# A change to a kernel

A Trainium2 kernel in Tile for eight cores. Each change is traced through the code before it is run; then its result is given, and at the end why.

## The inputs

From the reference program:

~~~python
kernel_name = 'mk_flamingo_gated_d1_seqx_r2_40905b'
~~~

The reference program's inputs, by name, type and shape, before any split over the cores:

~~~text
x: bfloat16 [4, 2048, 512]
ctx_1024: bfloat16 [4, 154, 512]
g_xattn: bfloat16 [1]
g_ffn: bfloat16 [1]
L0_xattn_Wq: bfloat16 [512, 512]
L0_xattn_Wk: bfloat16 [512, 512]
L0_xattn_Wv: bfloat16 [512, 512]
L0_xattn_Wo: bfloat16 [512, 512]
L0_ffn_W_r: bfloat16 [512, 512]
L0_ffn_W_k: bfloat16 [512, 512]
L0_ffn_W_v: bfloat16 [512, 512]
L0_ffn_mu_r: bfloat16 [512]
L0_ffn_mu_k: bfloat16 [512]
~~~

## The kernel

This version passes the check below. Lines that stand in the diff are not repeated here, as marked.

~~~python
# ... lines 1 to 4 stand in the diff
from concourse.kernels.custom_comms.operand import get_peer_info
F = mybir.ActivationFunctionType
A = mybir.AluOpType
BF = mybir.dt.bfloat16
F32 = mybir.dt.float32
PE = mybir.EngineType.PE
ACT = mybir.EngineType.Activation
DVE = mybir.EngineType.DVE
POOL = mybir.EngineType.Pool
SP = mybir.EngineType.SP
T = 1024
D = 512
CTX = 154
REM = CTX - 128
H = 16
SCALE = 32 ** -0.5
# ... lines 21 to 26 stand in the diff
        "ctx_1024": (("core_a", "core_b"), None, None),
    }
def kernel(tc, ins, outs):
    nc = tc.nc
    out = outs[0][:, :, :].rearrange("b (h i p) d -> p (b h) i d", h=2, p=128)
    with (
        tc.sbuf_pool(name="const", bufs=1) as cp,
        tc.sbuf_pool(name="work", bufs=2) as wp,
        tc.psum_pool(name="psB", bufs=4) as pb,
    ):
        ctx_a = cp.tile([128, D], BF, name="ctx_a")
        ctx_b = cp.tile([REM, D], BF, name="ctx_b")
        x = cp.tile([128, 8, D], BF, name="x")
        xin = ins["x"][0, :, :].rearrange("(i p) d -> p i d", p=128)
        def wt_load(key, name):
            w = cp.tile([128, 4, D], BF, name=name)
            nc.sync.dma_start_transpose(out=w[:], in_=ins[key][:, :])
            return w
        mu_b = cp.tile([128, 2, 4], BF, name="mu_b")
        g_b = cp.tile([128, 2], BF, name="g_b")
        nc.scalar.dma_start(out=x[:, 4:6, :], in_=xin[:, 4:6, :])
        nc.sync.dma_start(out=ctx_a[:], in_=ins["ctx_1024"][0, 0:128, :])
        nc.sync.dma_start(out=ctx_b[:], in_=ins["ctx_1024"][0, 128:CTX, :])
        nc.scalar.dma_start(out=x[:, 6:8, :], in_=xin[:, 6:8, :])
        with nc.allow_non_contiguous_dma(reason="small vectors"):
            nc.sync.dma_start(out=g_b[:, 0:1], in_=ins["g_xattn"][:].unsqueeze(0).to_broadcast([128, 1]))
            nc.sync.dma_start(out=g_b[:, 1:2], in_=ins["g_ffn"][:].unsqueeze(0).to_broadcast([128, 1]))
            wq_t = wt_load("L0_xattn_Wq", "wq_t")
            wk_t = wt_load("L0_xattn_Wk", "wk_t")
            nc.sync.dma_start(out=x[:, 0:4, :], in_=xin[:, 0:4, :])
            wv_t = wt_load("L0_xattn_Wv", "wv_t")
            wo_t = wt_load("L0_xattn_Wo", "wo_t")
            nc.sync.dma_start(out=mu_b[:, 0, :], in_=ins["L0_ffn_mu_r"][:].rearrange("(a p) -> p a", p=128))
            nc.sync.dma_start(out=mu_b[:, 1, :], in_=ins["L0_ffn_mu_k"][:].rearrange("(a p) -> p a", p=128))
        fk_t = wt_load("L0_ffn_W_k", "fk_t")
        fr_t = wt_load("L0_ffn_W_r", "fr_t")
        fv_t = wt_load("L0_ffn_W_v", "fv_t")
        ident = cp.tile([128, 128], BF, name="ident")
        masks.make_identity(nc, ident[:])
        ctx_t = cp.tile([128, 4, CTX], BF, name="ctx_t")
        ctx_r = cp.tile([128, 4, 128], BF, name="ctx_r")
        kz = cp.tile([128, H, 128], BF, name="kz")
        kb = cp.tile([128, 4, 128], BF, name="kb")
        vm = cp.tile([128, H, 33], BF, name="vm")
        vr = cp.tile([128, 4, 4, 33], BF, name="vr")
        ones = cp.tile([128, 128], BF, name="ones")
        diag = cp.tile([128, 128], BF, name="diag")
        heads = cp.tile([128, 4], BF, name="heads")
        mhalf = cp.tile([128, 2], F32, name="mhalf")
        nc.vector.memset(mhalf[:], -0.5)
        escale = cp.tile([128, 1], F32, name="escale")
        unsafe = cp.tile([128, 1], F32, name="unsafe")
        unsafes = cp.tile([128, 8, 1], F32, name="unsafes")
        flag = cp.tile([128, 1], mybir.dt.int32, name="flag")
        mu1 = cp.tile([128, 2, 4, 256], BF, name="mu1")
        tg = cp.tile([128, 2], F32, name="tg")
        tgh = cp.tile([128, 1], F32, name="tgh")
        nc.gpsimd.memset(kz[:], 0.0)
        nc.gpsimd.memset(kb[:], 0.0)
        nc.gpsimd.memset(vm[:, :, 32:33], 1.0)
        nc.gpsimd.memset(vr[:], 0.0)
        nc.vector.memset(ctx_r[:], 0.0)
        nc.vector.memset(ones[:], 1.0)
        nc.vector.memset(diag[:], 0.0)
        nc.vector.memset(heads[:], 0.0)
        for i in range(4):
            nc.gpsimd.memset(vr[32 * i : 32 * i + REM, :, i, 32:33], 1.0)
            nc.vector.memset(diag[32 * i : 32 * i + 32, 32 * i : 32 * i + 32], 1.0)
            nc.vector.memset(heads[32 * i : 32 * i + 32, i : i + 1], 1.0)
        kzv = kz[:].rearrange("p (g i) k -> p g i k", i=4)
        kt = cp.tile([128, 4, CTX], BF, name="kt")
        def context():
            pt = pb.tile([128, 4, 128], BF, name="tr", tag="B")
            for c in range(4):
                nc.tensor.transpose(pt[:, c, :], ctx_a[:, c * 128 : c * 128 + 128], ident[:])
            nc.scalar.copy(ctx_t[:, :, 0:128], pt[:])
            pt = pb.tile([128, 4, 32], BF, name="tr", tag="B")
            for c in range(4):
                nc.tensor.transpose(pt[:, c, 0:REM], ctx_b[:, c * 128 : c * 128 + 128], ident[0:REM, 0:REM])
            nc.scalar.copy(ctx_t[:, :, 128:CTX], pt[:, :, 0:REM])
        def keys():
            kp = pa.tile([128, 4, 256], F32, name="kp", tag="A")
            for g in range(4):
                for c in range(4):
                    nc.tensor.matmul(kp[:, g, 0:CTX], lhsT=wk_t[:, c, g * 128 : g * 128 + 128], rhs=ctx_t[:, c, :], start=(c == 0), stop=(c == 3))
            nc.scalar.copy(kt[:], kp[:, :, 0:CTX])
            yield
            for i in range(4):
                s = slice(32 * i, 32 * i + 32)
                nc.vector.tensor_copy(kzv[s, :, i, :], kt[s, :, 0:128])
                nc.gpsimd.tensor_copy(kb[s, :, 32 * i : 32 * i + REM], kt[s, :, 128:CTX])
        def score_bound():
            gp = pb.tile([128, 4, 128], F32, name="gp", tag="B")
            for g in range(4):
                for c in range(4):
                    w = wq_t[:, c, g * 128 : g * 128 + 128]
                    nc.tensor.matmul(gp[:, g, :], lhsT=w, rhs=w, start=(c == 0), stop=(c == 3))
            gram = cp.tile([128, 4, 128], BF, name="gram")
            nc.vector.tensor_tensor(gram[:], gp[:], diag[:].unsqueeze(1).to_broadcast([128, 4, 128]), op=A.mult)
            yield
            u = pa.tile([128, 4, 256], F32, name="u", tag="A")
            for g in range(4):
                nc.tensor.matmul(u[:, g, 0:CTX], lhsT=gram[:, g, :], rhs=kt[:, g, :], start=True, stop=True)
            p = cp.tile([128, 4, CTX], BF, name="gk")
            nc.vector.tensor_tensor(p[:], u[:, :, 0:CTX], kt[:], op=A.mult)
            yield
            kn = pb.tile([128, 2, 4, 4], F32, name="kn", tag="B")
            for g in range(4):
                for j, k in enumerate((0, CTX - 128)):
                    nc.tensor.matmul(kn[:, j, g, :], lhsT=p[:, g, k : k + 128], rhs=heads[:], start=True, stop=True)
            top = cp.tile([128, 1], F32, name="top")
            nc.vector.reduce_max(top[:], kn[:].rearrange("p a b c -> p (a b c)"), axis=mybir.AxisListType.X)
            bad = cp.tile([128, 1], BF, name="bad")
            nc.vector.tensor_scalar(bad[:], top[:], LIMIT * LIMIT / 16.0, None, op0=A.is_gt)
            yield
            cnt = pb.tile([128, 1], F32, name="cnt", tag="B")
# ... lines 143 to 165 stand in the diff
        rstd = cp.tile([128, 2, 8], F32, name="rstd")
        def ln_stats(w, i, src):
            nc.vector.bn_stats(stat[:, w, i, :], src)
            nc.vector.bn_aggr(mv[:, w, i, :], stat[:, w, i, :])
        def ln_rstd(w, i, n):
            nc.vector.tensor_scalar(ve[:, w, i : i + n], mv[:, w, i : i + n, 1], 1e-5, None, op0=A.add)
            nc.gpsimd.tensor_tensor(rstd[:, w, i : i + n], ve[:, w, i : i + n], mhalf[:, 0:n], op=A.pow)
        def ln_apply(w, i, src, dst):
            nc.vector.tensor_scalar(dst, src, mv[:, w, i, 0:1], rstd[:, w, i : i + 1], op0=A.subtract, op1=A.mult)
        xT = cp.tile([128, 4, T], BF, name="xT")
        qT = cp.tile([128, 4, T], BF, name="qT")
        pm = cp.tile([128, H, T], BF, name="pm")
        pr = cp.tile([128, 4, T], BF, name="pr")
        x2 = x
        nT = cp.tile([128, 4, T + 2], BF, name="nT")
        hs = cp.tile([128, 4], BF, name="hs")
# ... lines 182 to 192 stand in the diff
            for k in range(2):
                pt = pb.tile([128, 4, 128], BF, name="tr", tag="B")
                for c in range(4):
                    nc.tensor.transpose(pt[:, c, :], xn[:, k, c * 128 : c * 128 + 128], ident[:])
                evac(xT[:, :, (i + k) * 128 : (i + k) * 128 + 128], pt[:])
            yield
        def qproj(i, evacs):
            s = slice(i * 128, i * 128 + 256)
            for h in range(2):
                ps = pb.tile([128, 2, 256], F32, name="q", tag="B")
                for g in range(2):
                    for c in range(4):
                        k = (2 * h + g) * 128
# ... lines 206 to 301 stand in the diff
                    to = get_peer_info(arm.pa, ArmIdentity(phys(arm, 0), n=128).pa)
                    cc.remote_dma(rx[i][:, r - 1, :], x2[:, i, :], remote_sem=sems[i], pid=to.peer_pid, routing_id=to.peer_routing_id, dma_engine_mask=to.peer_dma_mask)
        def stores(order):
            for arm in tc.SwitchCoreId([POOL, SP], n=128):
                if arm.logical % 8 == 0:
                    for i in order:
# ... lines 308 to 313 stand in the diff
        def mask_bits(r):
            a = next(ArmIdentity(k, n=128) for k in range(128) if ArmIdentity(k, n=128).logical == r)
# ... lines 316 to 321 stand in the diff
            q = rx[0][:, 4, :].rearrange("p (h k) -> p h k", k=32)
            top, rest = (wp.tile([128, H], F32, name=n) for n in ("top", "rest"))
            rs = pf.tile([128, H, 32], F32, name="rs", tag="F")
            for g in range(4):
                nc.tensor.matmul(rs[:, 4 * g : 4 * g + 4, :].rearrange("p i k -> p (i k)"), lhsT=qT[:, g, s], rhs=kb[:, g, :], start=True, stop=True)
            nc.vector.reduce_max(rest[:], rs[:, :, 0:REM], axis=mybir.AxisListType.X)
            nc.vector.memset(q, 0.0)
            for g in range(4):
                hs_ = slice(4 * g, 4 * g + 4)
                ms = pf.tile([128, 4, 128], F32, name="ms", tag="F")
                for k in range(4):
                    nc.tensor.matmul(ms[:, k, :], lhsT=qT[:, g, s], rhs=kz[:, 4 * g + k, :], start=True, stop=True)
                nc.vector.reduce_max(top[:, hs_], ms[:], axis=mybir.AxisListType.X)
                nc.vector.tensor_tensor(top[:, hs_], top[:, hs_], rest[:, hs_], op=A.max)
                nc.vector.tensor_scalar(top[:, hs_], top[:, hs_], -SCALE, None, op0=A.mult)
                for k in range(4):
                    h = 4 * g + k
                    nc.scalar.activation(p[:, h, :], ms[:, k, :], F.Exp, scale=SCALE, bias=top[:, h : h + 1])
                    nc.scalar.activation(q[:, h, 0:REM], rs[:, h, 0:REM], F.Exp, scale=SCALE, bias=top[:, h : h + 1])
                pt = pb.tile([128, 4, 128], BF, name="tr", tag="B")
                for k in range(4):
                    nc.tensor.transpose(pt[:, k, :], p[:, 4 * g + k, :], ident[:])
                nc.vector.tensor_copy(pm[:, hs_, s], pt[:])
            pt = pb.tile([128, 4, 128], BF, name="tr", tag="B")
            for g in range(4):
                nc.tensor.transpose(pt[:, g, :], q[:, 4 * g : 4 * g + 4, :].rearrange("p i k -> p (i k)"), ident[:])
            nc.vector.tensor_copy(pr[:, :, s], pt[:])
        def halo():
            for arm in tc.SwitchCoreId([POOL], n=128):
                r = arm.logical % 8
                if r % 2 == 0:
                    to = get_peer_info(arm.pa, ArmIdentity(phys(arm, r + 1), n=128).pa)
                    cc.remote_dma(hr[:], hs[:], remote_sem=hsem, pid=to.peer_pid, routing_id=to.peer_routing_id, dma_engine_mask=to.peer_dma_mask & -to.peer_dma_mask)
                else:
                    cc.wait_inc(hsem, 1, acquire=[hr[:]])
        def run(order, **gens):
            for word in order.split():
                next(gens[word], None)
        if True:
# ... lines 361 to 416 stand in the diff
                    run("l l l", l=ln1(i, dve))
# ... lines 418 to 434 stand in the diff
~~~

## The check

Each version is built for the chip and then run in the instruction-level simulator with its race detector on. The run must end, and the outputs must be finite and agree with the reference within bounds. A version can fail by a data race, a semaphore race, a deadlock, NaN or inf, wrong values, a read of memory that it has not written, or a refusal by the build. The simulator fills memory that was never written with NaN and refuses most reads of bytes that still belong to an earlier tile. Tile gives a tile its slot at its first write; tiles of one tag take their slots in the order in which the code first writes them, while other ready work may be reordered; a deadlock over slots is found when the kernel is built. The race detector takes semaphore waits and drains, with what follows from them, as order. Queue order serves between TensorE's matmuls and transposes, except in the row-tile case below; on another engine it does not order a compute instruction's write after an earlier compute instruction's read, whatever the distance. It also counts as data races, when nothing orders them, two engines on one PSUM bank and 32-partition quadrant, reads included; two matmuls from different row tiles of one tiling mode into one bank and quadrant; and two Pool instructions in which different Q7 cores both read or both write the same 16 partitions, the cores being counted from each operand's start partition. A wait on an engine's compute instruction covers its earlier compute instructions. Most reads of SBUF or PSUM bytes last written under another tensor's name are refused, padding included.

## Change 1, to the kernel above

~~~diff
--- before.py
+++ after.py
@@ -1,4 +1,5 @@
 from contextlib import ExitStack
+from functools import partial
 import concourse.masks as masks
 from concourse import mybir
 from concourse.libnrt import ArmIdentity
@@ -21,6 +22,18 @@
 GROUPS = [[5], [6, 7], [0, 1], [2, 3], [4]]
 LIMIT = 75.0
 ALL = [list(range(8))]
+ORDER = """
+    q6b n0 cr ls2 tg n1 s10 q6be' t0 x10 s12 ls3 t1 tc0 vb x12 lv mu lp s18 tc1' vbe mub s11 x18 q0b n2 fvs x11 t2
+    n3 s16 q0be s14 x16 tc2 q0a x14 s19 t3 q0ae' s15 tc3' va x15 q2b vae x19 s13 q2be s17 x13 q2a x17 s06 A06
+    q2ae' A15 R06 x06 A16 s01 R16 A07 x01 A05 R07 B6 s05 R05 C6 s07 x05 R15 O6 x07 s00 X6 B5 x00 s09 M6 C5' A14
+    A17 S6 s03 R17 x09 O5 V6 P6 x03 N6 B7 s02 X5 A04 C7' x02 s04 M5 R04 O7 R14 x04 S5' E6 B4 F6 A01 X7 s08 C4 V5
+    R01 A02 P5 x08 O4 M7 R02 N5 S7 A03 X4 A11 E5 V7 R11 A12 P7 F5 R12 A13 B1 N7 A10 C1 R03 B2 R13 E7 C2 M4 A00 F7'
+    S4 B3 R00 d1' O2 V4 R10 O1 C3' hs X2 P4 B0 m11 O3 m01' C0 M2 N4 S2 j11 O0 X1 k7 V2 X3 ent X0 E4 a7 k6 M3 j01
+    S3 b7' r7 F4' a6 M0 P2 V3 M1 b6 P3 N2 v7 h7 d0' N3 E3 u7 S1 v6 halo m10 F3 V1 m00 w7' r6 j10 j00 d4 k5 P1 h6
+    m14 z7 N1 u6 E2 a5 E1 j14 r5 S0 w6 F2' z6 b5 hc V0 k4 m04 F1 j04 h5 d3 P0 v5 a4 N0 m03' b4 m13 r4 u5 j13 v4 h4
+    w5 j03 k3 z5 u4 E0 a3 r3 w4' F0 b3 d2 k2 z4 h3 m12 v3 a2 j12 m02' b2' r2 u3 w3 k1 h2 z3 j02 v2 a1 b1' r1 u2 w2
+    v1 h1 z2 k0 u1 w1 r0 a0 z1 b0' h0 v0 u0 w0 z0
+"""
 def input_shard_spec():
     return {
         "x": (("core_a", "core_b"), "hbm", None),
@@ -143,23 +156,6 @@
             nc.tensor.matmul(cnt[:], lhsT=ones[:], rhs=bad[:], start=True, stop=True)
             nc.vector.tensor_scalar(escale[:], cnt[:], 0.5, SCALE, op0=A.is_lt, op1=A.mult)
             nc.vector.tensor_copy(unsafe[:], cnt[:])
-        def values():
-            nc.scalar.activation(tg[:], g_b[:], F.Tanh)
-            for i in range(4):
-                nc.gpsimd.tensor_copy(ctx_r[:, :, 32 * i : 32 * i + REM], ctx_t[:, :, 128:CTX])
-            vp = [pb.tile([128, D], F32, name="vp", tag="B")]
-            for c in range(4):
-                nc.tensor.matmul(vp[0][:], lhsT=ctx_t[:, c, 0:128], rhs=wv_t[:, c, :], start=(c == 0), stop=(c == 3))
-            nc.vector.tensor_scalar(vm[:, :, 0:32], vp[0][:].rearrange("p (h d) -> p h d", h=H), tg[:, 0:1], None, op0=A.mult)
-            yield
-            vp.append(pb.tile([128, D], F32, name="vp", tag="B"))
-            for c in range(4):
-                nc.tensor.matmul(vp[1][:], lhsT=ctx_r[:, c, :], rhs=wv_t[:, c, :], start=(c == 0), stop=(c == 3))
-            for i in range(4):
-                s = slice(32 * i, 32 * i + REM)
-                nc.vector.tensor_scalar(
-                    vr[s, :, i, 0:32], vp[1][s, :].rearrange("p (g i d) -> p g i d", g=4, i=4)[:, :, i, :], tg[s, 0:1], None, op0=A.mult)
-            yield
         stat = cp.tile([128, 2, 8, 6], F32, name="stat")
         mv = cp.tile([128, 2, 8, 2], F32, name="mv")
         ve = cp.tile([128, 2, 8], F32, name="ve")
@@ -182,11 +178,11 @@
         hr = cp.tile([128, 4], BF, name="hr")
         rx = [cp.tile([128, 7, D], BF, name=f"rx{i}") for i in range(8)]
         def ln1(i, evac):
-            xn = wp.tile([128, 2, D], BF, name="xn")
             for k in range(2):
                 ln_stats(0, i + k, x[:, i + k, :])
             ln_rstd(0, i, 2)
             yield
+            xn = wp.tile([128, 2, D], BF, name="xn")
             for k in range(2):
                 ln_apply(0, i + k, x[:, i + k, :], xn[:, k, :])
             yield
@@ -206,96 +202,109 @@
                         nc.tensor.matmul(ps[:, g, :], lhsT=wq_t[:, c, k : k + 128], rhs=xT[:, c, s], start=(c == 0), stop=(c == 3))
                 evacs[h](qT[:, 2 * h : 2 * h + 2, s], ps[:])
                 yield
-        def scores(hf):
-            s = slice(hf * 512, hf * 512 + 512)
-            for g in range(4):
-                for j in range(3 if g % 2 else 2):
-                    ps = pa.tile([128, 2, 512], F32, name="s", tag="A")
-                    for k in range(2):
-                        lhsT, rhs = (kz[:, 4 * g + 2 * j + k, :], qT[:, g, s]) if j < 2 else (kb[:, g - 1 + k, :], qT[:, g - 1 + k, s])
-                        nc.tensor.matmul(ps[:, k, :], lhsT=lhsT, rhs=rhs, start=True, stop=True)
-                    p = pm[:, 4 * g + 2 * j : 4 * g + 2 * j + 2, s] if j < 2 else pr[:, g - 1 : g + 1, s]
-                    nc.scalar.activation(p, ps[:], F.Exp, scale=escale[:, 0:1])
-                    yield
-        def attn_out(i, evac):
+        st = {}
+        def copy(alt, engines):
+            return (nc.scalar.copy, nc.vector.tensor_copy)[(engines == "va") ^ alt]
+        def av(i, h, alt):
             s = slice(i * 128, i * 128 + 128)
-            ao = wp.tile([128, D], BF, name="ao")
-            for hh in range(2):
-                ps = pb.tile([128, 8, 33], F32, name="av", tag="B")
-                for k in range(2):
-                    nc.tensor.matmul(ps[:, 4 * k : 4 * k + 4, :], lhsT=pr[:, 2 * hh + k, s], rhs=vr[:, 2 * hh + k, :, :], start=(k == 0), stop=False, skip_group_check=True)
-                for k in range(8):
-                    nc.tensor.matmul(ps[:, k, :], lhsT=pm[:, 8 * hh + k, s], rhs=vm[:, 8 * hh + k, :], start=False, stop=(k == 7), skip_group_check=True)
-                rc = wp.tile([128, 8, 1], F32, name="rc")
-                nc.vector.reciprocal(rc[:], ps[:, :, 32:33])
-                nc.vector.tensor_tensor(
-                    ao[:, hh * 256 : hh * 256 + 256].rearrange("p (h d) -> p h d", h=8), ps[:, :, 0:32], rc[:].to_broadcast([128, 8, 32]), op=A.mult)
-            yield
-            pt = pb.tile([128, 4, 128], BF, name="tr", tag="B")
+            ps = st["av", i, h] = pb.tile([128, 8, 33], F32, name="av", tag="B")
+            for k in range(2):
+                nc.tensor.matmul(ps[:, 4 * k : 4 * k + 4, :], lhsT=pr[:, 2 * h + k, s], rhs=vr[:, 2 * h + k, :, :], start=(k == 0), stop=False, skip_group_check=True)
+            for k in range(8):
+                nc.tensor.matmul(ps[:, k, :], lhsT=pm[:, 8 * h + k, s], rhs=vm[:, 8 * h + k, :], start=False, stop=(k == 7), skip_group_check=True)
+        def norm(i, h, alt):
+            ps = st["av", i, h]
+            if ("ao", i) not in st:
+                st["ao", i] = wp.tile([128, D], BF, name="ao")
+            ao = st["ao", i]
+            rc = wp.tile([128, 8, 1], F32, name="rc")
+            nc.vector.reciprocal(rc[:], ps[:, :, 32:33])
+            nc.vector.tensor_tensor(
+                ao[:, h * 256 : h * 256 + 256].rearrange("p (h d) -> p h d", h=8), ps[:, :, 0:32], rc[:].to_broadcast([128, 8, 32]), op=A.mult)
+        def ao_t(i, alt):
+            ao = st.pop(("ao", i))
+            pt = st["aop", i] = pb.tile([128, 4, 128], BF, name="tr", tag="B")
             for c in range(4):
                 nc.tensor.transpose(pt[:, c, :], ao[:, c * 128 : c * 128 + 128], ident[:])
-            aoT = wp.tile([128, 4, 128], BF, name="aoT")
-            evac(aoT[:], pt[:])
-            yield
-            ps = pb.tile([128, 512], F32, name="o", tag="B")
-            for c in range(4):
-                nc.tensor.matmul(ps[:], lhsT=aoT[:, c, :], rhs=wo_t[:, c, :], start=(c == 0), stop=(c == 3))
-            nc.vector.tensor_tensor(x2[:, i, :], ps[:], x[:, i, :], op=A.add)
-            xn = wp.tile([128, D], BF, name="xn2")
-            ln_stats(1, i, x2[:, i, :])
-            ln_rstd(1, i, 1)
-            yield
-            ln_apply(1, i, x2[:, i, :], xn[:])
-            yield
-            pt = pb.tile([128, 4, 128], BF, name="tr", tag="B")
-            for c in range(4):
-                nc.tensor.transpose(pt[:, c, :], xn[:, c * 128 : c * 128 + 128], ident[:])
-            nc.scalar.copy(nT[:, :, 2 + i * 128 : 2 + i * 128 + 128], pt[:])
-        def mix(k):
-            tiles = GROUPS[k]
-            n = len(tiles) * 128
-            a = 1 + tiles[0] * 128
-            cur = nT[:, :, a + 1 : a + 1 + n]
-            xm = [wp.tile([128, 4, 256], BF, name="xm%d" % w) for w in range(2)]
-            d = wp.tile([128, 4, 256], BF, name="d")
-            for j, i in enumerate(tiles):
-                mixed[i] = [xm[w][:, :, j * 128 : j * 128 + 128] for w in range(2)]
-            last = k == len(GROUPS) - 1
-            eng = nc.vector if last else nc.gpsimd
-            eng.tensor_tensor(d[:, :, 0:n], cur, nT[:, :, a : a + n], op=A.subtract)
-            yield
-            for w in (1, 0):
-                eng = nc.vector
-                eng.tensor_tensor(xm[w][:, :, 0:n], d[:, :, 0:n], mu1[:, w, :, 0:n], op=A.mult)
-                nc.vector.tensor_tensor(xm[w][:, :, 0:n], xm[w][:, :, 0:n], cur, op=A.add)
-                if w:
-                    yield
-        mixed = {}
-        def ffn(i):
-            xr, xk = mixed[i]
-            ps = pf.tile([128, 4, 128], F32, name="k", tag="F")
+        def ao_copy(i, alt):
+            t = st["aoT", i] = wp.tile([128, 4, 128], BF, name="aoT")
+            copy(alt, "av")(t[:], st["aop", i][:])
+        def o_proj(i, alt):
+            ps = st["o", i] = pb.tile([128, 512], F32, name="o", tag="B")
+            for c in range(4):
+                nc.tensor.matmul(ps[:], lhsT=st["aoT", i][:, c, :], rhs=wo_t[:, c, :], start=(c == 0), stop=(c == 3))
+        def residual(i, alt):
+            nc.vector.scalar_tensor_tensor(x2[:, i, :], st["o", i][:], 1.0, x[:, i, :], op0=A.mult, op1=A.add, accum_out=stat[:, 1, i, 0:1])
+        def mean(i, alt):
+            nc.vector.tensor_scalar(mv[:, 1, i, 0:1], stat[:, 1, i, 0:1], -1.0 / D, None, op0=A.mult)
+        def squares(i, alt):
+            xn = st["xn", i] = wp.tile([128, D], BF, name="xn2")
+            q = mv[:, 1, i, 1:2]
+            if alt:
+                nc.vector.scalar_tensor_tensor(xn[:], x2[:, i, :], mv[:, 1, i, 0:1], x2[:, i, :], op0=A.add, op1=A.mult, accum_out=q)
+            else:
+                nc.scalar.activation(xn[:], x2[:, i, :], F.Square, bias=mv[:, 1, i, 0:1], accum_out=q)
+        def var(i, alt):
+            nc.vector.tensor_scalar(ve[:, 1, i : i + 1], mv[:, 1, i, 1:2], 1.0 / D, 1e-5, op0=A.mult, op1=A.add)
+        def power(i, alt):
+            nc.gpsimd.tensor_tensor(rstd[:, 1, i : i + 1], ve[:, 1, i : i + 1], mhalf[:, 0:1], op=A.pow)
+        def apply(i, alt):
+            nc.vector.tensor_scalar(st["xn", i][:], x2[:, i, :], mv[:, 1, i, 0:1], rstd[:, 1, i : i + 1], op0=A.add, op1=A.mult)
+        def n_t(i, alt):
+            pt = st["np", i] = pb.tile([128, 4, 128], BF, name="tr", tag="B")
+            for c in range(4):
+                nc.tensor.transpose(pt[:, c, :], st["xn", i][:, c * 128 : c * 128 + 128], ident[:])
+        def n_copy(i, alt):
+            copy(alt, "av")(nT[:, :, 2 + i * 128 : 2 + i * 128 + 128], st["np", i][:])
+        def span(k):
+            n, a = len(GROUPS[k]) * 128, 1 + GROUPS[k][0] * 128
+            return n, nT[:, :, a + 1 : a + 1 + n], nT[:, :, a : a + n]
+        def diff(k, alt):
+            n, cur, prev = span(k)
+            d = st["d", k] = wp.tile([128, 4, 256], BF, name="d")
+            (nc.gpsimd if alt else nc.vector).tensor_tensor(d[:, :, 0:n], cur, prev, op=A.subtract)
+        def mix_mul(k, w, alt):
+            n, cur, prev = span(k)
+            m = st["xm", k, w] = wp.tile([128, 4, 256], BF, name="xm%d" % w)
+            (nc.gpsimd if alt else nc.vector).tensor_tensor(m[:, :, 0:n], st["d", k][:, :, 0:n], mu1[:, w, :, 0:n], op=A.mult)
+        def mix_add(k, w, alt):
+            n, cur, prev = span(k)
+            m = st["xm", k, w]
+            nc.vector.tensor_tensor(m[:, :, 0:n], m[:, :, 0:n], cur, op=A.add)
+            for j, i in enumerate(GROUPS[k]):
+                st["mix", i, w] = m[:, :, j * 128 : j * 128 + 128]
+        def k_proj(i, alt):
+            ps = st["k", i] = pf.tile([128, 4, 128], F32, name="k", tag="F")
             for g in range(4):
                 for c in range(4):
-                    nc.tensor.matmul(ps[:, g, :], lhsT=fk_t[:, c, g * 128 : g * 128 + 128], rhs=xk[:, c, :], start=(c == 0), stop=(c == 3))
-            rl = wp.tile([128, 4, 128], BF, name="rl")
-            nc.scalar.activation(rl[:], ps[:], F.Relu)
-            ka = wp.tile([128, 4, 128], BF, name="ka")
-            nc.vector.tensor_tensor(ka[:], rl[:], rl[:], op=A.mult)
-            yield
-            ps = pf.tile([128, 512], F32, name="r", tag="F")
-            for c in range(4):
-                nc.tensor.matmul(ps[:], lhsT=xr[:, c, :], rhs=fr_t[:, c, :], start=(c == 0), stop=(c == 3))
-            th = wp.tile([128, 512], BF, name="th")
-            nc.scalar.activation(th[:], ps[:], F.Tanh, scale=0.5)
-            yield
-            ps = pf.tile([128, 512], F32, name="v", tag="F")
-            for c in range(4):
-                nc.tensor.matmul(ps[:], lhsT=ka[:, c, :], rhs=fv_t[:, c, :], start=(c == 0), stop=(c == 3))
-            u = wp.tile([128, 512], BF, name="u")
-            nc.vector.scalar_tensor_tensor(u[:], th[:], 1.0, ps[:], op0=A.add, op1=A.mult)
-            eng = nc.vector
-            eng.tensor_tensor(x2[:, i, :], u[:], x2[:, i, :], op=A.add)
-        def send(i):
+                    nc.tensor.matmul(ps[:, g, :], lhsT=fk_t[:, c, g * 128 : g * 128 + 128], rhs=st["mix", i, 1][:, c, :], start=(c == 0), stop=(c == 3))
+        def relu(i, alt):
+            rl = st["rl", i] = wp.tile([128, 4, 128], BF, name="rl")
+            nc.scalar.activation(rl[:], st["k", i][:], F.Relu)
+        def square(i, alt):
+            ka, rl = wp.tile([128, 4, 128], BF, name="ka"), st["rl", i]
+            st["ka", i] = ka
+            if alt:
+                nc.vector.tensor_tensor(ka[:], rl[:], rl[:], op=A.mult)
+            else:
+                nc.scalar.activation(ka[:], rl[:], F.Square)
+        def r_proj(i, alt):
+            ps = st["r", i] = pf.tile([128, 512], F32, name="r", tag="F")
+            for c in range(4):
+                nc.tensor.matmul(ps[:], lhsT=st["mix", i, 0][:, c, :], rhs=fr_t[:, c, :], start=(c == 0), stop=(c == 3))
+        def tanh(i, alt):
+            th = st["th", i] = wp.tile([128, 512], BF, name="th")
+            nc.scalar.activation(th[:], st["r", i][:], F.Tanh, scale=0.5)
+        def v_proj(i, alt):
+            ps = st["v", i] = pf.tile([128, 512], F32, name="v", tag="F")
+            for c in range(4):
+                nc.tensor.matmul(ps[:], lhsT=st["ka", i][:, c, :], rhs=fv_t[:, c, :], start=(c == 0), stop=(c == 3))
+        def gate(i, alt):
+            u = st["u", i] = wp.tile([128, 512], BF, name="u")
+            nc.vector.scalar_tensor_tensor(u[:], st["th", i][:], 1.0, st["v", i][:], op0=A.add, op1=A.mult)
+        def result(i, alt):
+            (nc.gpsimd if alt else nc.vector).tensor_tensor(x2[:, i, :], st["u", i][:], x2[:, i, :], op=A.add)
+        def send(i, alt=0):
             for arm in tc.SwitchCoreId([POOL], n=128):
                 r = arm.logical % 8
                 if r:
@@ -308,6 +317,11 @@
                         nc.sync.dma_start(out=out[:, 0, i, :], in_=x2[:, i, :])
                         cc.wait_inc(sems[i], SEM_TOTAL, acquire=[rx[i][:]])
                         nc.sync.dma_start(out=out[:, 1:8, i, :], in_=rx[i][:])
+        def last_token(alt):
+            nc.vector.tensor_copy(hs[:], nT[:, :, T + 1])
+            nc.vector.tensor_scalar(hr[:], hs[:], 0.0, None, op0=A.mult)
+        def first_token(alt):
+            nc.vector.tensor_copy(nT[:, :, 1], hr[:])
         def phys(arm, r):
             want = arm.logical - arm.logical % 8 + r
             return next(k for k in range(128) if ArmIdentity(k, n=128).logical == want)
@@ -316,6 +330,99 @@
             z = ArmIdentity(phys(a, 0), n=128)
             return bin(get_peer_info(a.pa, z.pa).peer_dma_mask).count("1")
         SEM_TOTAL = sum(mask_bits(r) for r in range(1, 8))
+        def ln1_stats(i, alt):
+            ln_stats(0, i, x[:, i, :])
+        def ln1_var(alt):
+            nc.vector.tensor_scalar(ve[:, 0, 2:4], mv[:, 0, 2:4, 1], 1e-5, None, op0=A.add)
+        def ln1_power(alt):
+            nc.gpsimd.tensor_tensor(rstd[:, 0, 2:4], ve[:, 0, 2:4], mhalf[:, 0:2], op=A.pow)
+        def ln1_apply(i, alt):
+            if ("x1", i // 2) not in st:
+                st["x1", i // 2] = wp.tile([128, 2, D], BF, name="xn")
+            ln_apply(0, i, x[:, i, :], st["x1", i // 2][:, i % 2, :])
+        def x_t(i, alt):
+            pt = st["xp", i] = pb.tile([128, 4, 128], BF, name="tr", tag="B")
+            for c in range(4):
+                nc.tensor.transpose(pt[:, c, :], st["x1", i // 2][:, i % 2, c * 128 : c * 128 + 128], ident[:])
+        def x_copy(i, alt):
+            copy(alt, "va")(xT[:, :, i * 128 : i * 128 + 128], st["xp", i][:])
+        def q_proj(i, h, alt):
+            ps = st["q", i, h] = pb.tile([128, 2, 256], F32, name="q", tag="B")
+            for g in range(2):
+                for c in range(4):
+                    k = (2 * h + g) * 128
+                    nc.tensor.matmul(ps[:, g, :], lhsT=wq_t[:, c, k : k + 128], rhs=xT[:, c, i * 128 : i * 128 + 256], start=(c == 0), stop=(c == 3))
+        def q_copy(i, h, alt, engines):
+            copy(alt, engines)(qT[:, 2 * h : 2 * h + 2, i * 128 : i * 128 + 256], st["q", i, h][:])
+        def v_main(alt):
+            ps = st["vp"] = pb.tile([128, D], F32, name="vp", tag="B")
+            for c in range(4):
+                nc.tensor.matmul(ps[:], lhsT=ctx_t[:, c, 0:128], rhs=wv_t[:, c, :], start=(c == 0), stop=(c == 3))
+        def v_main_copy(alt):
+            nc.vector.tensor_scalar(vm[:, :, 0:32], st["vp"][:].rearrange("p (h d) -> p h d", h=H), tg[:, 0:1], None, op0=A.mult)
+        def v_rest(alt):
+            ps = st["vq"] = pb.tile([128, D], F32, name="vp", tag="B")
+            for c in range(4):
+                nc.tensor.matmul(ps[:], lhsT=ctx_r[:, c, :], rhs=wv_t[:, c, :], start=(c == 0), stop=(c == 3))
+        def v_rest_copy(alt):
+            for i in range(4):
+                s = slice(32 * i, 32 * i + REM)
+                nc.vector.tensor_scalar(
+                    vr[s, :, i, 0:32], st["vq"][s, :].rearrange("p (g i d) -> p g i d", g=4, i=4)[:, :, i, :], tg[s, 0:1], None, op0=A.mult)
+        def ctx_copies(alt):
+            for i in range(4):
+                nc.gpsimd.tensor_copy(ctx_r[:, :, 32 * i : 32 * i + REM], ctx_t[:, :, 128:CTX])
+        def gates(alt):
+            nc.scalar.activation(tg[:], g_b[:], F.Tanh)
+        def scale_v(alt):
+            nc.vector.tensor_scalar(tgh[:], tg[:, 1:2], 0.5, None, op0=A.mult)
+            nc.vector.tensor_scalar(fv_t[:].rearrange("p a d -> p (a d)"), fv_t[:].rearrange("p a d -> p (a d)"), tgh[:, 0:1], None, op0=A.mult)
+        def mu_minus(alt):
+            nc.vector.tensor_scalar(mu1[:, :, :, 0], mu_b[:], 1.0, None, op0=A.subtract)
+        def mu_spread(alt):
+            nc.gpsimd.tensor_copy(mu1[:, :, :, 1:256], mu1[:, :, :, 0:1].to_broadcast([128, 2, 4, 255]))
+        def score(hf, n, alt):
+            s = slice(hf * 512, hf * 512 + 512)
+            ps = st["s", hf, n] = pa.tile([128, 2, 512], F32, name="s", tag="A")
+            g, j = 2 * (n // 5), n % 5
+            for k in range(2):
+                if j == 4:
+                    nc.tensor.matmul(ps[:, k, :], lhsT=kb[:, g + k, :], rhs=qT[:, g + k, s], start=True, stop=True)
+                else:
+                    nc.tensor.matmul(ps[:, k, :], lhsT=kz[:, 4 * g + 2 * j + k, :], rhs=qT[:, g + j // 2, s], start=True, stop=True)
+        def exp(hf, n, alt):
+            s = slice(hf * 512, hf * 512 + 512)
+            g, j = 2 * (n // 5), n % 5
+            p = pr[:, g : g + 2, s] if j == 4 else pm[:, 4 * g + 2 * j : 4 * g + 2 * j + 2, s]
+            nc.scalar.activation(p, st["s", hf, n][:], F.Exp, scale=escale[:, 0:1])
+        steps = {
+            "q6b": partial(q_proj, 6, 1), "q6be": partial(q_copy, 6, 1, engines="av"), "lv": ln1_var, "lp": ln1_power,
+            "ls2": partial(ln1_stats, 2), "ls3": partial(ln1_stats, 3), "tg": gates, "cr": ctx_copies,
+            "va": v_main, "vae": v_main_copy, "vb": v_rest, "vbe": v_rest_copy, "mu": mu_minus, "mub": mu_spread, "fvs": scale_v,
+            "hs": last_token, "hc": first_token,
+        }
+        for i in range(4):
+            steps.update({f"n{i}": partial(ln1_apply, i), f"t{i}": partial(x_t, i), f"tc{i}": partial(x_copy, i)})
+        for i in (0, 2):
+            for h in range(2):
+                n = f"q{i}" + "ab"[h]
+                steps.update({n: partial(q_proj, i, h), n + "e": partial(q_copy, i, h, engines="va")})
+        for hf in range(2):
+            for j in range(10):
+                steps.update({f"s{hf}{j}": partial(score, hf, j), f"x{hf}{j}": partial(exp, hf, j)})
+        TILE = dict(B=ao_t, C=ao_copy, O=o_proj, X=residual, M=mean, S=squares, V=var, P=power, N=apply, E=n_t, F=n_copy,
+                    k=k_proj, a=relu, b=square, r=r_proj, h=tanh, v=v_proj, u=gate, w=result, z=send)
+        for i in range(8):
+            steps.update({n + str(i): partial(f, i) for n, f in TILE.items()})
+            for h in range(2):
+                steps.update({f"A{h}{i}": partial(av, i, h), f"R{h}{i}": partial(norm, i, h)})
+        for k in range(len(GROUPS)):
+            steps[f"d{k}"] = partial(diff, k)
+            for w in range(2):
+                steps.update({f"m{w}{k}": partial(mix_mul, k, w), f"j{w}{k}": partial(mix_add, k, w)})
+        def do(words):
+            for word in words.split():
+                steps[word.rstrip("'")](alt=word.endswith("'"))
         def safe_scores(i):
             s = slice(i * 128, i * 128 + 128)
             p = rx[0][:, 0:4, :].rearrange("p a (b k) -> p (a b) k", k=128)
@@ -361,56 +468,33 @@
             front = ExitStack()
             pa = front.enter_context(tc.psum_pool(name="psA", bufs=2))
             act, dve = nc.scalar.copy, nc.vector.tensor_copy
-            l4, l6, l0, l2 = ln1(4, act), ln1(6, act), ln1(0, dve), ln1(2, dve)
-            sb, kk, s1, s0 = score_bound(), keys(), scores(1), scores(0)
-            q4, q6, q0, q2 = qproj(4, (act, act)), qproj(6, (act, act)), qproj(0, (dve, dve)), qproj(2, (dve, dve))
-            v = values()
-            with tc.manual_schedule(engines={PE, POOL, ACT, DVE}):
+            l4, l6, l0 = ln1(4, act), ln1(6, act), ln1(0, dve)
+            sb, kk, q4, q6 = score_bound(), keys(), qproj(4, (act, act)), qproj(6, (act, act))
+            with tc.manual_schedule(engines={PE, POOL, ACT, DVE, SP}):
                 next(l4)
                 context()
-                run("l6 l4 sb l4 k l6 q4 l0 sb l6 k q4 l2 sb q6 sb s l0 q6 s l2 s l0 s q0 s l2 q0 s q2 s q2 s v s v s",
-                    sb=sb, k=kk, l4=l4, l6=l6, q4=q4, q6=q6, l0=l0, l2=l2, q0=q0, q2=q2, s=s1, v=v)
-                next(v, None)
-                nc.vector.tensor_scalar(mu1[:, :, :, 0], mu_b[:], 1.0, None, op0=A.subtract)
-                nc.gpsimd.tensor_copy(mu1[:, :, :, 1:256], mu1[:, :, :, 0:1].to_broadcast([128, 2, 4, 255]))
-                nc.vector.tensor_scalar(tgh[:], tg[:, 1:2], 0.5, None, op0=A.mult)
-                nc.vector.tensor_scalar(fv_t[:].rearrange("p a d -> p (a d)"), fv_t[:].rearrange("p a d -> p (a d)"), tgh[:, 0:1], None, op0=A.mult)
-            A_, B_, C_, D_ = (attn_out(i, dve) for i in (4, 5, 6, 7))
-            E_, F_, G_, H_ = (attn_out(i, act) for i in (0, 1, 2, 3))
-            run("s A s B s A s A C B s s B D C A s A s C D B s B s", s=s0, A=A_, B=B_, C=C_, D=D_)
+                run("l6 l4 sb l4 k l6 q4 l0 sb l6 k q4 sb q6 sb", sb=sb, k=kk, l4=l4, l6=l6, q4=q4, q6=q6, l0=l0)
+                words, scored = ORDER.split(), 0
+                for word in words:
+                    if word[0] == "k" and scored == 20:
+                        scored = 0
+                        front.close()
+                        pf = front.enter_context(tc.psum_pool(name="psF", bufs=4))
+                    if word == "ent":
+                        cc = front.enter_context(tc.collective(replica_groups=ALL, shared_outs=[hr[:], unsafes[:], *[t[:] for t in rx]], sems=10))
+                        hsem, usem, *sems = cc.sems
+                        cc.remote_dma_broadcast_einops(unsafes[:], unsafe[:], remote_sem=usem, repeat="R p f -> S p R f")
+                    elif word == "halo":
+                        halo()
+                        cc.wait_inc(usem, 16, acquire=[unsafes[:]])
+                    else:
+                        do(word)
+                        scored += word[0] == "x"
+                stores([int(word[1]) for word in words if word[0] == "z"])
+                nc.vector.reduce_max(flag[:], unsafes[:].rearrange("p r f -> p (r f)"), axis=mybir.AxisListType.X)
+                again = nc.values_load(flag[0:1, 0:1], min_val=0, max_val=128)
             front.close()
             pf = front.enter_context(tc.psum_pool(name="psF", bufs=4))
-            m5, m6, m0, m2, m4 = (mix(k) for k in range(5))
-            f = [ffn(i) for i in range(8)]
-            run("E m5 D F m5 E f C m5 C f E G F f", C=C_, D=D_, E=E_, F=F_, G=G_, f=f[5], m5=m5)
-            run("D D m6 F H m6 G", D=D_, F=F_, G=G_, H=H_, m6=m6)
-            nc.vector.tensor_copy(hs[:], nT[:, :, T + 1])
-            nc.vector.tensor_scalar(hr[:], hs[:], 0.0, None, op0=A.mult)
-            with tc.collective(replica_groups=ALL, shared_outs=[hr[:], unsafes[:], *[t[:] for t in rx]], sems=10) as cc:
-                hsem, usem, *sems = cc.sems
-                cc.remote_dma_broadcast_einops(unsafes[:], unsafe[:], remote_sem=usem, repeat="R p f -> S p R f")
-                halo()
-                run("f E m6 E f G H", f=f[6], E=E_, G=G_, H=H_, m6=m6)
-                send(5)
-                run("f F F", f=f[6], F=F_)
-                cc.wait_inc(usem, 16, acquire=[unsafes[:]])
-                nc.vector.tensor_copy(nT[:, :, 1], hr[:])
-                run("m0 f H f G m0 G f m0", f=f[7], G=G_, H=H_, m0=m0)
-                send(6)
-                run("f H H m2 f f", f=f[0], H=H_, m2=m2)
-                send(7)
-                run("f m2 f m2 f", f=f[1], m2=m2)
-                send(0)
-                run("f m4 f f", f=f[2], m4=m4)
-                send(1)
-                run("f m4 m4 f f", f=f[3], m4=m4)
-                send(2)
-                run("f f f", f=f[4])
-                send(3)
-                send(4)
-                nc.vector.reduce_max(flag[:], unsafes[:].rearrange("p r f -> p (r f)"), axis=mybir.AxisListType.X)
-                again = nc.values_load(flag[0:1, 0:1], min_val=0, max_val=128)
-                stores((5, 6, 7, 0, 1, 2, 3, 4))
             with tc.If(again > 0):
                 nc.sync.dma_start(out=x[:], in_=xin)
                 for i in (0, 2, 4, 6):
@@ -418,17 +502,15 @@
                     run("q q", q=qproj(i, (dve, dve)))
                 for i in range(8):
                     safe_scores(i)
-                    run("a a a a a", a=attn_out(i, dve))
-                nc.vector.tensor_copy(hs[:], nT[:, :, T + 1])
-                nc.vector.tensor_scalar(hr[:], hs[:], 0.0, None, op0=A.mult)
+                    do(" ".join(w + str(i) for w in "A0 A1 R0 R1 B C O X M S V P N E F".split()))
+                do("hs")
                 with tc.collective(replica_groups=ALL, shared_outs=[hr[:], *[t[:] for t in rx]], sems=9) as cc:
                     hsem, *sems = cc.sems
                     halo()
-                    nc.vector.tensor_copy(nT[:, :, 1], hr[:])
+                    do("hc")
                     for k, tiles in enumerate(GROUPS):
-                        run("m m m", m=mix(k))
+                        do(" ".join(w + str(k) for w in "d m1 j1 m0 j0".split()))
                         for i in tiles:
-                            run("f f f", f=ffn(i))
-                            send(i)
+                            do(" ".join(w + str(i) for w in "k a b r h v u w z".split()))
                     stores((5, 6, 7, 0, 1, 2, 3, 4))
             front.close()
~~~

### Trace

1. The diff, in order.
 - `partial` import and `ORDER`, a word list.
 - `values()` deleted; its work returns as `cr`, `tg`, `va`, `vae`, `vb`, `vbe`.
 - `ln1`: `xn` is allocated after the first yield.
 - `scores`, `attn_out`, `mix`, `ffn` become single steps sharing `st`; tags B, A, F and work tags ao, aoT, xn2, d, xm0, xm1, rl, ka, th, u. Layer norm 2 uses `accum_out` and a negated mean.
 - `last_token`, `first_token`, then the `steps` table and `do`.
 - The main body runs `ORDER`, swaps psA for psF at the first `k` word after 20 exps, enters the collective at `ent`, and adds SP to the manual schedule.
 - The safe path calls the new steps.

2. Do the generators and words cover all the front work? `l4` gets next plus two, `l6` three: stats, apply, transposes. `l0` gets one, so stats and rstd of tiles 0 and 1; `n0`, `n1` apply them. `sb` gets four, `k` two, `q4` two, and `q6` one, which is h=0; `q6b` and `q6be'` do h=1. Tiles 2 and 3: `ls2 ls3 lv lp`, then `n2 n3`. `s10` and `s12` read qT groups 0 and 1 only, which q6 h=0 wrote; `s18` comes after `q6be'`. Covered.

3. Is each score consumed after its exp? For n=4, g=0 and j=4: kb 0,1 into pr 0:2. For n=7, g=2 and j=2: kz heads 12,13 with qT group 3. `A06` needs x10 to x14, `A15` x15 to x19; the last, `x17`, precedes both. `A01` needs x00 to x04, and `x04` stands before it. `A11` needs x05 to x09; `x08` is earlier. vm and vr are filled by `vae` and `vbe` before `A06`; `cr` precedes `vb` and `tg` precedes both. Complete.

4. Can tag B, four slots, deadlock? Front: q6b, t0, t1, vb, q0b, t2, q0a, t3, va, q2b, q2a, with releases interleaved, and no more than four live. Middle: A06, A15, R06, A16, R16, A07, A05 leave {15,07,05}; R07, then B6 gives three; R05, C6, R15 empty it. The densest stretch is `A13 B1 N7 A10`: {03,13,tr1,10}, exactly four, then `C1` frees one before `B2`. Late: `O2 V4 R10 O1 C3'` peaks at three, `O3` and `O0` at three. No fifth tile is requested ahead of a release.

5. Tag A, two slots: `s19`, `s15`, then `x15`, `x19`, then `s13`; never three. Swap of pools: twenty x words are counted by `x08`; the first k word is `k7`, later, so `front.close()` drops only psA, since `ent` comes after `k7`. psA held 2 x 4 KiB, psB 4 x 2 KiB: 8 banks. psF takes 4 banks. `scored = 0` stops a second swap. The final close leaves the collective, then psF.

6. Work tags at two slots. ao: R07 holds 7, B6 frees 6, and R05 takes the slot; later R01, R02, B1, R03, B2, B3, R00. aoT: C1, C2, O2, O1, C3', O3, C0. xn2: S6, S5', E6, S7, E5, E7, S4, S2, E4, S3, E3, S1, E2, E1, S0. xn: l4, l6, x1/0, x1/1, each predecessor transposed beforehand. All have a release in front.

7. xm and d: `m14` needs the slot of `m11`, whose last readers k7 and k6 precede it. `m13` follows k5, `m12` follows k4. `m04` follows r6, `m03'` r5, `m02'` r4. d4 follows m11 and m01', d3 follows m10 and m00, d2 follows m14 and m04. Tag F: k7, a7, k6, r7, a6, v7, h7, u7, v6, r6, k5: three live at most there.

8. Does every diff have its columns of nT? d1 covers 770 to 1025 with previous column 769, so tiles 5, 6, 7: `F5`, `F6`, `F7'` stand before `d1'`. d0 needs column 641 of tile 4: `F4'` precedes. d4 needs tile 3: `F3` precedes. d3 needs tile 1: `F1` precedes. d2 starts at column 1, written by `hc`, and `F0` comes just before. `k2` reads group 3 (tiles 2,3), filled by j13; `k1` follows j12, `r1` follows j02.

9. Layer norm 2 arithmetic: `residual` sums to stat; `mean` gives -mean; `squares` on ScalarE is Square(x + bias), accumulated, which the Trainium skill describes as adding the fp32 results along the free dimension. The alternative, used only as `S5'`, is (x - mean) * x, whose sum equals D times the variance, provided `accum_out` sums. The builder's accumulation operator with `op1=A.mult` is not printed; the use in `residual` is a sum under either reading. `apply` adds -mean and multiplies by rstd. Each chain X, M, S, V, P, N, E is in order, also for tile 0.

10. Operand legality. `residual` and `gate` each have one PSUM tensor input. The primed Pool steps `d1'`, `m01'`, `w7'` and the like touch only SBUF, so the skill's rule against GpSimd with PSUM is kept. `copy` with a prime only swaps ScalarE and VectorE. PSUM writes by TensorE stay in the former shapes.

11. Semaphores and the collective. `hs` writes hr before `ent`, so the zeroing precedes entry. `halo` and the usem wait to 16 follow the broadcast at `ent`. `hc` comes after `halo`. Each `z` follows its `w`, and all follow `ent`. Even cores send hs with no `wait_inc` ahead of it, and every core broadcasts before its first `wait_inc`, so no circle of cores arises from these waits. The store list comes from the z words, all eight. Each sems[i] is raised by seven cores and waited on at `SEM_TOTAL`, as before. Whether the builder accepts entering the collective inside the manual schedule is not printed.

12. In-place x2 = x: `X` of a tile comes after its `n` or `l` apply; `result` writes x2 after `gate`; sends follow. Tile derives these waits from tile accesses, the new steps included.

13. Safe path: "A0" + "3" gives A03; `m1` + k gives m1k. `ao` was popped, so `norm` allocates it afresh; other `st` entries are rebound before they are read. pf is the reopened pool.

14. Weighing: no ordering gap, slot cycle or missing writer appears. The riskiest new access is the B slot of `A10`, four live, closed by `C1` before `B2`. Remaining doubt lies with `accum_out` on `S5'` and builder rules for the collective in a manual schedule. The forecast is a pass.

Verdict before the run: it passes the check (chance of passing: 77 in 100).

### Result

The version passed the check.

## Why change 1 passed

A near version deadlocked:

~~~text
concourse.bass_interp.DeadlockException: Deadlock detected!
Tile ao_538 (needed by I-541, InstTensorTensor from kernel.py::222) is waiting for a slot of tag 'ao' (without tag= or offset=, a tile's tag is its name) of pool 'work' (bufs=2); all of that tag's slots are held by ao_510, ao_534.
Tile av_565 (needed by I-566, InstMatmult from kernel.py::212) is waiting for a slot of tag 'B' of pool 'psB' (bufs=4); all of that tag's slots are held by av_514, av_542, av_554, q_525.
If the tiles on a line above must be live at the same time, raise bufs= for their tag or give some of them another tag.
[cut]
~~~

From that version to this one:

~~~diff
--- before.py
+++ after.py
@@ -24,14 +24,14 @@
 ALL = [list(range(8))]
 ORDER = """
-    ls3 cr s13 tg s10 n1 x13 mu q6b n0 mub ls2 x10 s14 lv q6be' t0 x14 s12 lp va n2 x12 n3 s18 vae tc0' s17 x18
-    fvs t3 t2 vb tc2 x17 s16 tc3' vbe s15 x16 q2a x15 s19 q2b q2ae' x19 s11 q2be' t1 A15 tc1 x11 A14 R15 A16 q0b
-    R14 R16 A05 q0be A17 A06 R05 A07 s09 R17 s07 R07 x09 B5 A04 R06 B7 x07 C5' s05 R04 B6 q0a C7 x05 B4 s06 q0ae'
-    s08 x06 O7 x08 s01 C4' X7 O5 x01 M7 s00 C6' S7 X5 A12 x00 O6 V7 R12 P7 M5 N7 S5 s04 X6 E7 x04 A11 V5 M6 P5 s02
-    S6' A13 F7 R11 s03 x02 V6 O4 hs P6 N5 R13 ent x03 E5 N6 A10 X4 E6 F5 R10 A03 F6 A00 R03 A02 A01 R00 d1' B3 R01
-    C3 B0 R02 O3 M4 C0' S4' halo B1 B2 C1 m11 O0 m01' V4 X3 O1 C2 j11 M3 X0 S3 k7 P4 j01 O2 N4 a7 V3 M0 hc X1 P3
-    b7 E4 N3 r7 M1 F4 S0' d0' X2 E3 h7 v7 F3' S1 V0 m10 d4' M2 k6 m00 u7 P0 j10 r6 a6 V1 w7 P1 N0 b6 z7 j00 k5 m04
-    h6 N1 j04 v6 a5 m14 j14 b5 E1 u6 E0 S2 v5 F1' F0 w6 V2 r5 d2 z6 m12 k4 h5 P2 j12 m02' u5 r4 a4 N2 b4' k1 w5 h4
-    z5 j02 v4 a1 b1' E2 u4 r1 F2 w4 d3 v1 z4 h1 m13 k0 u1 m03' j13 r0 a0 w1 b0' k3 h0 z1 j03 v0 a3 b3 r3 u0 w0 v3
-    h3 z0 k2 u3 w3 r2 a2 z3 b2' h2 v2 u2 w2 z2
+    q6b n0 cr ls2 tg n1 s10 q6be' t0 x10 s12 ls3 t1 tc0 vb x12 lv mu lp s18 tc1' vbe mub s11 x18 q0b n2 fvs x11 t2
+    n3 s16 q0be s14 x16 tc2 q0a x14 s19 t3 q0ae' s15 tc3' va x15 q2b vae x19 s13 q2be s17 x13 q2a x17 s06 A06
+    q2ae' A15 R06 x06 A16 s01 R16 A07 x01 A05 R07 B6 s05 R05 C6 s07 x05 R15 O6 x07 s00 X6 B5 x00 s09 M6 C5' A14
+    A17 S6 s03 R17 x09 O5 V6 P6 x03 N6 B7 s02 X5 A04 C7' x02 s04 M5 R04 O7 R14 x04 S5' E6 B4 F6 A01 X7 s08 C4 V5
+    R01 A02 P5 x08 O4 M7 R02 N5 S7 A03 X4 A11 E5 V7 R11 A12 P7 F5 R12 A13 B1 N7 A10 C1 R03 B2 R13 E7 C2 M4 A00 F7'
+    S4 B3 R00 d1' O2 V4 R10 O1 C3' hs X2 P4 B0 m11 O3 m01' C0 M2 N4 S2 j11 O0 X1 k7 V2 X3 ent X0 E4 a7 k6 M3 j01
+    S3 b7' r7 F4' a6 M0 P2 V3 M1 b6 P3 N2 v7 h7 d0' N3 E3 u7 S1 v6 halo m10 F3 V1 m00 w7' r6 j10 j00 d4 k5 P1 h6
+    m14 z7 N1 u6 E2 a5 E1 j14 r5 S0 w6 F2' z6 b5 hc V0 k4 m04 F1 j04 h5 d3 P0 v5 a4 N0 m03' b4 m13 r4 u5 j13 v4 h4
+    w5 j03 k3 z5 u4 E0 a3 r3 w4' F0 b3 d2 k2 z4 h3 m12 v3 a2 j12 m02' b2' r2 u3 w3 k1 h2 z3 j02 v2 a1 b1' r1 u2 w2
+    v1 h1 z2 k0 u1 w1 r0 a0 z1 b0' h0 v0 u0 w0 z0
 """
 def input_shard_spec():
~~~

It holds because `ORDER` never first-writes a tile while every slot of its tag is held by tiles whose last readers stand later on the engines' fixed queues. Under `tc.manual_schedule` each engine follows its own written order, so such a word waits for ever when every one of those readers stands behind it on its own engine's queue or waits, directly or not, for work that it holds up.

The near version breaks this in its own `ORDER`. It writes `A15 tc1 x11 A14 R15 A16 q0b R14 R16`. `R15` and `R14` take both `ao` slots (tiles 5 and 4) and free the B tiles of `A15` and `A14`; those of `A16` and `q0b` stay held. `R16` needs a third `ao`, which only `B5` or `B4` frees, and both stand far later. `A05` and `A17` then take the other two B slots, and `A06` finds none: `R16` would free `A16`'s, and `q0be`, `R05` and `R17`, which would free the rest, stand behind `R16` on VectorE, while `B5` stands behind `A06` on TensorE. The message lists `av_514, av_542, av_554, q_525` as holders, and `ao_510, ao_534` for `ao`. In written order these are the tiles of `A16`, `A05`, `A17` and `q0b`, and of `R15` and `R14`; the stuck `ao_538` is the one of `R16`, and `av_565` the one of `A06`.

In this version the norms run `R06 R16 R07 B6 R05`: ao holds 6 and 7, `B6` frees 6 before tile 5's first write. Later `C7'` follows `B7`, which stands before `R04`, and `B5` before it too.

On a chip. No chip run of this version is shown, and a pass in the simulator leaves that open.

The trace in hindsight. Step 6 decided it: "R07 holds 7, B6 frees 6, and R05 takes the slot" is the `ao` rule that the near version breaks. A recount of step 4 finds four B tiles live only at `A13 B1 N7 A10`, so its bound and its densest stretch both stand. Step 9 left `accum_out` with `op1=A.mult` unprinted, and step 11 left open entering the collective inside the manual schedule; the pass settles both for the checker.

To carry over. When a hand-written word order fixes every engine's queue under Tile, walk each tag's live tiles along it: outside control-flow blocks, no slot deadlock arises if, before each first write, the last access to some slot's tile already stands earlier, for SBUF work tags with two slots as much as for PSUM.
